# A change to a kernel

A Trainium2 kernel in raw Bass. Each change is traced through the code before it is run; then its result is given, and at the end why.

## The kernel

This version passes the check below. Parts that the changes do not touch are left out, as marked.

~~~python
from contextlib import ExitStack
import concourse.bass as bass
from concourse import mybir
F32 = mybir.dt.float32
F32R = mybir.dt.float32r
ALU = mybir.AluOpType
ACT = mybir.ActivationFunctionType
AX = mybir.AxisListType
P = 128
def f(ap):
    return ap.bitcast(F32)
def newton_rsqrt(e, nc, x, y0, a, out, step):
    sem, n = step
    e.scalar_tensor_tensor(a, x, -0.5, y0, ALU.mult, ALU.mult).then_inc(sem, 1)
    e.wait_ge(sem, n + 1)
    e.tensor_tensor(a, a, y0, ALU.mult).then_inc(sem, 1)
    e.wait_ge(sem, n + 2)
    return e.scalar_tensor_tensor(out, a, 1.5, y0, ALU.add, ALU.mult)
def self_attention(nc, x, Wq, bq, Wk, bk, Wv, bv, x1):
    B, S, E = x.shape
    D, H = Wq.shape[1:]
    G = Wk.shape[2]
    R = H // G
    C = E // P
    DG = D * G
    TPB = S // P
    with ExitStack() as ctx:
        def sb(name, shape, dt=F32):
            return ctx.enter_context(nc.sbuf_tensor(name, shape, dt))
        def sem(name):
            return ctx.enter_context(nc.semaphore(name))
# ... lines 32 to 47 left out
        tr = [ctx.enter_context(nc.psum_tensor(f"a_tr{i}", [P, C, P], F32)) for i in range(TPB)]
        pq = [ctx.enter_context(nc.psum_tensor(f"a_pq{i}", [P, 512], F32)) for i in range(TPB)]
# ... lines 50 to 78 left out
        def _(e):
            e.dma_start(w_raw[:], Wq.rearrange("(c p) d h -> p c (d h)", p=P)).then_inc(s_w, 16)
            e.dma_start(w[:, :, DG:2 * DG], Wk.rearrange("(c p) d g -> p c (d g)", p=P)).then_inc(s_w, 16)
            e.dma_start(w[:, :, 2 * DG:], Wv.rearrange("(c p) d g -> p c (d g)", p=P)).then_inc(s_w, 16)
            e.dma_start(b_raw[:], bq.rearrange("(o d) h -> o (d h)", o=1)).then_inc(s_w, 16)
            e.dma_start(bias[:, DG:2 * DG], bk.rearrange("(o d) g -> o (d g)", o=1)).then_inc(s_w, 16)
            e.dma_start(bias[:, 2 * DG:], bv.rearrange("(o d) g -> o (d g)", o=1)).then_inc(s_w, 16)
            with e.Fori(0, B) as b:
                for t in range(TPB):
                    e.wait_ge(s_st[t], 16 * b + 16)
                    e.dma_start(xt[:, t, :], x[bass.ds(b, 1), t * P:(t + 1) * P, :]
                                .rearrange("o p e -> (o p) e")).then_inc(s_x[t], 16)
                for t in range(TPB):
                    e.wait_ge(s_x1, TPB * b + t + 1)
                    e.dma_start(x1[bass.ds(b, 1), t * P:(t + 1) * P, :]
                                .rearrange("o p e -> (o p) e"), xt[:, t, :]).then_inc(s_st[t], 16)
            for t in range(TPB):
                e.wait_ge(s_st[t], 16 * B + 16)
        @block.gpsimd
        def _(e):
            for t in range(TPB):
                e.sem_inc(s_st[t], 16)
            e.memset(ones[:], 1.0).then_inc(s_cst, 1)
            e.memset(ident[:], 0.0).then_inc(s_cst, 1)
            e.wait_ge(s_cst, 2)
            e.affine_select(out=ident[:], in_=ident[:], compare_op=ALU.not_equal, fill=1.0, base=0,
                            pattern=[[-1, P]], channel_multiplier=1).then_inc(s_cst, 1)
            with e.Fori(0, B) as b:
                for t in range(TPB):
                    e.wait_ge(s_qkv, TPB * b + t + 1)
                    q = qkv[:, t, 0:DG].rearrange("p (d g) -> p d g", g=G)
                    k = qkv[:, t, DG:2 * DG].rearrange("p (e g) -> p e g", g=G)
                    e.tensor_tensor(prod[:, t, :].rearrange("p (d e g) -> p d e g", d=D, e=D),
                                    q.unsqueeze(2).to_broadcast([P, D, D, G]),
                                    k.unsqueeze(1).to_broadcast([P, D, D, G]), ALU.mult).then_inc(s_p1, 1)
                for t in range(TPB):
                    e.wait_ge(s_pr, TPB * b + t + 1)
                    v = qkv[:, t, 2 * DG:].rearrange("p (e g) -> p g e", g=G)
                    e.tensor_tensor(prod[:, t, :].rearrange("p (d g e) -> p d g e", d=D, g=G),
                                    sc[:, t].unsqueeze(2).to_broadcast([P, D, G, D]),
                                    v.unsqueeze(1).to_broadcast([P, D, G, D]), ALU.mult).then_inc(s_p2, 1)
        @block.tensor
        def _(e):
            e.wait_ge(s_cst, 3)
            e.wait_ge(s_wr, 2)
            e.wait_ge(s_w, 96)
            with e.Fori(0, B) as b:
                for t in range(TPB):
                    e.wait_ge(s_x[t], 16 * b + 16)
                    for c in range(C):
                        ins = e.transpose(tr[t][:, c, :], xt[:, t, c * P:(c + 1) * P], ident[:])
                    ins.then_inc(s_tr, 1)
                for t in range(TPB):
                    e.wait_ge(s_xT, TPB * b + t + 1)
                    for c in range(C):
                        e.matmul(pq[t][:, 0:3 * DG], xT[:, t, c, :], w[:, c, :], start=(c == 0), stop=False)
                    e.matmul(pq[t][:, 0:3 * DG], ones[:], bias[:], start=False, stop=True).then_inc(s_pq, 1)
        @block.scalar
        def _(e):
            e.preload_act_table_set("natural_log_exp_and_others")
            with e.Fori(0, B) as b:
                for t in range(TPB):
                    n = TPB * b + t + 1
                    e.wait_ge(s_tr, n)
                    e.activation(xT[:, t], tr[t][:], ACT.Copy).then_inc(s_xT, 1)
                for t in range(TPB):
                    n = TPB * b + t + 1
                    e.wait_ge(s_pq, n)
                    e.activation(qkv[:, t, :], pq[t][:, 0:3 * DG], ACT.Copy).then_inc(s_qkv, 1)
                for t in range(TPB):
                    n = TPB * b + t + 1
                    e.wait_ge(s_sh, n)
                    e.activation(sc[:, t], sc[:, t], ACT.Exp, scale=float(D) ** -0.5).then_inc(s_ex, 1)
                for t in range(TPB):
                    n = TPB * b + t + 1
                    e.wait_ge(s_va, n)
                    e.activation(rs[:, t, 1:2], rs[:, t, 0:1], ACT.Ln).then_inc(s_ln, 1)
                    e.wait_ge(s_ln, n)
                    e.activation(rs[:, t, 2:3], rs[:, t, 1:2], ACT.Exp, scale=-0.5).then_inc(s_y0, 1)
# ... lines 158 to 163 left out
                def scores(t):
                    n = TPB * b + t + 1
                    e.wait_ge(s_p1, n)
                    e.reduce_sum(sc[:, t], prod[:, t, :].rearrange("p (d e g) -> p d e g", d=D, e=D), AX.X)\
                        .then_inc(s_sc, 1)
                    e.wait_ge(s_sc, n)
                    e.reduce_max(stat[:, t, 0, :], sc[:, t], AX.X).then_inc(s_mx, 1)
                    e.wait_ge(s_mx, n)
                    e.tensor_tensor(sc[:, t], sc[:, t], stat[:, t, 0, :].unsqueeze(2).to_broadcast([P, D, D]),
                                    ALU.subtract).then_inc(s_sh, 1)
# ... lines 174 to 209 left out
START, MID, TURN, LAST = "start", "mid", "turn", "last"
def cross_attention(nc, ctx_in, Wq, Wk, Wv, Wo, qw, kw, x1, y_out):
    B, L, E = ctx_in.shape
    S = x1.shape[1]
    HD = P
    KVH = Wk.shape[1] // HD
    GR = Wq.shape[1] // HD // KVH
    C = E // P
    TPB = S // P
    NK = L + S
    NJ = -(-NK // P)
    TAIL = NK - (NJ - 1) * P
    NKP = NJ * P
    NQ = GR * TPB
    CH = [(c * 512, min(512, NK - c * 512)) for c in range(-(-NK // 512))]
    CH = [(o, n + n % 2) for o, n in CH]
    SETS = [list(range(4 * s, min(4 * s + 4, NJ))) for s in range(-(-NJ // 4))]
    assert TPB == 2 and GR == 4 and C == 4 and len(CH) == 4 and len(SETS) == 4 and NQ == 8
    SPLIT = 1024
    H1 = 8
    EPS = 1e-6
    X_IN_STEP = {i: [n for n in range(NJ) if n * (NQ - 1) // NJ + 1 == i] for i in range(1, NQ)}
    def ring_order(kind):
        order = []
        if kind == START:
            order += [("X", n) for n in range(NJ)]
        else:
            for i in range(1, NQ):
                order += [("T", i - 1, s) for s in range(4)]
                if kind == TURN:
                    order += [("X", n) for n in X_IN_STEP[i]]
            order += [("T", NQ - 1, s) for s in range(4)]
        if kind == LAST:
            return order + [("O", 0), ("O", 1)]
        order += [("KT", 0), ("KT", 1), ("Q", 0), ("Q", 1), ("QT", 0), ("QT", 1), ("KT", 2)]
        if kind != START:
            order += [("O", 0)]
        order += [("KT", 3)]
        if kind != START:
            order += [("O", 1)]
        return order
    RING = {k: ring_order(k) for k in (START, MID, TURN, LAST)}
    HI = {k: [x for x in v if x[0] in ("X", "T", "KT", "QT")] for k, v in RING.items()}
    assert len(RING[MID]) % 3 == 0 and len(RING[TURN]) % 3 == 0
    class Unit:
        def __init__(self, kind, b, h):
            self.kind, self.b, self.h = kind, b, h
            self.u = -1 if kind == START else b * KVH + h
            def before(table):
                if kind == START:
                    return 0
                per_batch = (KVH - 1) * len(table[MID]) + len(table[TURN])
                return len(table[START]) + b * per_batch + h * len(table[MID])
            self.ring0, self.hi0 = before(RING), before(HI)
        def ring(self, *label):
            return self.ring0 + RING[self.kind].index(label) + 1
        def hi(self, *label):
            return self.hi0 + HI[self.kind].index(label) + 1
        def bank(self, *label):
            first = 0 if self.kind == START else len(RING[START])
            return (first + RING[self.kind].index(label)) % 3
        def has_next(self):
            return self.kind != LAST
    def units(e, body):
        body(Unit(START, 0, 0))
        with e.Fori(0, B - 1) as b:
            with e.Fori(0, KVH - 1) as h:
                body(Unit(MID, b, h))
            body(Unit(TURN, b, KVH - 1))
        with e.Fori(0, KVH - 1) as h:
            body(Unit(MID, B - 1, h))
        body(Unit(LAST, B - 1, KVH - 1))
    with ExitStack() as ctx:
        def sb(name, shape, dt=F32):
            return ctx.enter_context(nc.sbuf_tensor(name, shape, dt))
        def sem(name):
            return ctx.enter_context(nc.semaphore(name))
        def pair(name, shape):
            return sb(name + "_hi", shape, F32R), sb(name + "_lo", shape, F32R)
# ... lines 289 to 309 left out
        S_ps = ctx.enter_context(nc.psum_tensor("S_ps", [P, 4 * 512], F32))
        ring_ps = [ctx.enter_context(nc.psum_tensor(f"ring{i}", [P, 512], F32)) for i in range(3)]
        OT_ps = ctx.enter_context(nc.psum_tensor("OT_ps", [P, 512], F32))
# ... lines 313 to 321 left out
        s_full = sem("ring_full")
        s_free = sem("ring_free")
        s_hi = sem("ring_hi_copied")
        s_sc = sem("scores_full")
        s_max = sem("chunk_max")
# ... lines 327 to 335 left out
        s_kv = sem("KV_full")
        s_sq = sem("squares")
# ... lines 338 to 342 left out
        s_nat = sem("rows_normed")
        s_vh = sem("V_hi_copied")
        s_vl = sem("V_lo_copied")
        block = ctx.enter_context(nc.Block())
        def target(label, bank):
            ps = ring_ps[bank][:]
            if label[0] == "T":
                _, i, s = label
                n, q = len(SETS[s]), (i % TPB) * P
                return (ps[:, 0:n * P].rearrange("p (j q) -> p j q", q=P),
                        PT_hi[:, 4 * s:4 * s + n, q:q + P], PT_lo[:, 4 * s:4 * s + n, q:q + P])
            if label[0] == "KT":
                n = len(SETS[label[1]]) * P
                at = label[1] * 512
                return ps[:, 0:n], KT_hi[:, at:at + n], KT_lo[:, at:at + n]
            if label[0] == "QT":
                q = label[1] * P
                return (ps.rearrange("p (h q) -> p h q", q=P), QT_hi[:, :, q:q + P], QT_lo[:, :, q:q + P])
            n = label[1]
            rows = P if n < NJ - 1 else TAIL
            return (ps.rearrange("p (c k) -> p c k", k=P)[:, :, 0:rows],
                    kvT_hi[:, :, n * P:n * P + rows], kvT_lo[:, :, n * P:n * P + rows])
        JOBS = [("KV", 0), ("KV", 1), ("Q", 0), ("Q", 1), ("KV", 2), ("KV", 3)]
        OUT = {("KV", g): ("KT", g) for g in range(4)} | {("Q", t): ("QT", t) for t in range(TPB)}
        def job_no(U, job):
            return 6 * (U.u + 1) + JOBS.index(job) + 1
        def job_source(U, job):
            if job[0] == "Q":
                return ring_ps[U.bank(*job)][:].rearrange("p (h d) -> p h d", d=HD)
            g = job[1]
            a = 4 * (g % 2)
            return KV_ps[:, a:a + len(SETS[g]), 0:HD]
        def v_source(g):
            a = 4 * (g % 2)
            return KV_ps[:, a:a + len(SETS[g]), HD:2 * HD]
        def weights_split(U, n):
            return 2 * n if U.kind == START else 2 * (3 + 5 * U.u + n)
        @block.sync
        def _(e):
# ... lines 382 to 388 left out
            def body(U):
# ... lines 390 to 393 left out
                if U.has_next():
# ... lines 395 to 399 left out
                    for a in range(2):
                        free(1 + a)
                        e.dma_start(stage[:].rearrange("p (c n) -> p c n", c=2),
                                    wq[:, 2 * a:2 * a + 2, bass.ts(h, GR * HD)]).then_inc(s_wd, 16)
                    job = 3
                if U.kind != START:
                    for a in range(2):
                        free(job + a)
                        e.dma_start(stage[:].rearrange("p (c n) -> p c n", c=2),
                                    wo[:, bass.ds(U.h * GR + 2 * a, 2), :]).then_inc(s_wd, 16)
                if U.kind in (TURN, LAST):
                    e.wait_ge(s_free, U.ring("O", 1))
                    e.dma_start(y_out[bass.ds(U.b, 1)].rearrange("o (t p) e -> p (o t) e", p=P), y[:])\
                        .then_inc(s_yd, 16)
# ... lines 414 to 419 left out
        def _(e):
# ... lines 421 to 429 left out
            def body(U):
# ... lines 431 to 434 left out
                else:
                    e.wait_ge(s_full, U.ring0)
                def split(src, hi, lo, loads):
                    nonlocal dmas, n
                    dmas = dmas + 16 * loads
                    e.wait_ge(s_wd, dmas)
                    e.tensor_tensor(hi, src, one[:].unsqueeze(2).to_broadcast(list(src.shape)), ALU.mult).then_inc(s_ws, 1)
                    e.wait_ge(s_ws, weights_split(U, n) + 1)
                    e.tensor_tensor(lo, src, f(hi), ALU.subtract).then_inc(s_ws, 1)
                    n += 1
                if U.has_next():
# ... lines 446 to 455 left out
        def _(e):
            e.wait_ge(s_id, 2)
            e.wait_ge(s_pad, 3)
            def three(out, l_hi, l_lo, r_hi, r_lo, first, last):
                e.matmul(out, l_hi, r_hi, start=first, stop=False)
                e.matmul(out, l_hi, r_lo, start=False, stop=False)
                return e.matmul(out, l_lo, r_hi, start=False, stop=last)
            def body(U):
                u = U.u
                def take(*label):
                    if not (U.kind == START and RING[START].index(label) < 3):
                        e.wait_ge(s_free, U.ring(*label) - 3)
                    return ring_ps[U.bank(*label)][:]
                def rows_in(n):
                    before = 0 if U.kind == START else (U.b + 1) * len(range(n % 2, NJ, 2))
                    e.wait_ge(s_xd[n % 2], 16 * (before + n // 2 + 1))
                    ps = take("X", n)
                    rows = P if n < NJ - 1 else TAIL
                    for c in range(C):
                        ins = e.transpose(ps[:, c * P:c * P + rows], nat[0:rows, n % 2, c, :],
                                          ident[0:rows, 0:rows])
                    ins.then_inc(s_full, 1)
                def scores(i, c):
                    at, n = CH[c]
                    g, q = i % NQ // TPB, (i % TPB) * P
                    if i == NQ:
                        if c == 0:
                            e.wait_ge(s_free, U.ring("KT", 1))
                            e.wait_ge(s_free, U.ring("QT", 1))
                            e.wait_ge(s_nat, job_no(U, ("KV", 2)))
                            e.wait_ge(s_vl, 4 * (u + 1) + 3)
                        elif c == 2:
                            e.wait_ge(s_free, U.ring("KT", 2))
                            e.wait_ge(s_nat, job_no(U, ("KV", 3)))
                            e.wait_ge(s_vl, 4 * (u + 1) + 4)
                        elif c == 3:
                            e.wait_ge(s_free, U.ring("KT", 3))
                    elif c <= 1:
                        e.wait_ge(s_exp, 2 * (NQ * u + i - 1) + 1 + c)
                    three(S_ps[:, c * 512:c * 512 + n], QT_hi[:, g, q:q + P], QT_lo[:, g, q:q + P],
                          KT_hi[:, at:at + n], KT_lo[:, at:at + n], True, True).then_inc(s_sc, 1)
                def turn(i, s):
                    if s == 0:
                        e.wait_ge(s_pn, NQ * u + i + 1)
                        e.wait_ge(s_pa, NQ * u + i + 1)
                    ps = take("T", i, s)
                    for k, j in enumerate(SETS[s]):
                        ins = e.transpose(ps[:, k * P:(k + 1) * P], prob[:, i % 2, j * P:(j + 1) * P], ident[:])
                    ins.then_inc(s_full, 1)
                def pv(g, js):
                    for j in js:
                        if j == 0:
                            e.wait_ge(s_ol, GR * u + g + 1)
                        if j % 4 == 0:
                            e.wait_ge(s_free, U.ring("T", TPB * g + 1, j // 4))
                        ins = three(OT_ps[:, 0:TPB * P], V_hi[:, j, :], V_lo[:, j, :],
                                    PT_hi[:, j, :], PT_lo[:, j, :], j == 0, j == NJ - 1)
                    if js[-1] == NJ - 1:
                        ins.then_inc(s_of, 1)
                def kv(g, ks):
                    if ks[0] == SETS[g][0]:
                        if g == 0:
                            e.wait_ge(s_ws, weights_split(U, 1))
                        if g < 2:
                            if U.kind == START:
                                e.wait_ge(s_free, NJ)
                            else:
                                e.wait_ge(s_exp, 2 * NQ * (u + 1))
                                if U.kind == TURN:
                                    e.wait_ge(s_free, U.ring("X", NJ - 1))
                        else:
                            e.wait_ge(s_nat, job_no(U, ("KV", g - 2)))
                            e.wait_ge(s_vl, 4 * (u + 1) + g - 1)
                    for j in ks:
                        out = KV_ps[:, 4 * (g % 2) + j % 4, :]
                        for c in range(C):
                            ins = three(out, kvT_hi[:, c, j * P:(j + 1) * P], kvT_lo[:, c, j * P:(j + 1) * P],
                                        Wkv_hi[:, c, :], Wkv_lo[:, c, :], c == 0, c == C - 1)
                    if ks[-1] == SETS[g][-1]:
                        ins.then_inc(s_kv, 1)
                def queries(t):
                    if t == 0:
                        e.wait_ge(s_ws, weights_split(U, 3))
                    ps = take("Q", t)
                    for c in range(C):
                        ins = three(ps, kvT_hi[:, c, t * P:(t + 1) * P], kvT_lo[:, c, t * P:(t + 1) * P],
                                    Wq_hi[:, c, :], Wq_lo[:, c, :], c == 0, c == C - 1)
                    ins.then_inc(s_full, 1)
                def rows_out(job):
                    e.wait_ge(s_nat, job_no(U, job))
                    ps = take(*OUT[job])
                    n = GR if job[0] == "Q" else len(SETS[job[1]])
                    for k in range(n):
                        ins = e.transpose(ps[:, k * P:(k + 1) * P], nat[:, JOBS.index(job) % 2, k, :], ident[:])
                    ins.then_inc(s_full, 1)
                def output(t):
                    if t == 0:
                        e.wait_ge(s_ws, weights_split(U, 5 if U.has_next() else 2))
                        e.wait_ge(s_ol, GR * (u + 1) + 1)
                    ps = take("O", t)
                    for g in range(GR):
                        ins = three(ps, OT_hi[:, g, t * P:(t + 1) * P], OT_lo[:, g, t * P:(t + 1) * P],
                                    Wo_hi[:, g, :], Wo_lo[:, g, :], g == 0, g == GR - 1)
                    ins.then_inc(s_full, 1)
                first_half, rest = list(range(H1)), list(range(H1, NJ))
                if U.kind == START:
                    for n in range(NJ):
                        rows_in(n)
                    for g in range(2):
                        kv(g, SETS[g])
                        rows_out(("KV", g))
                else:
                    for i in range(1, NQ):
# ... lines 569 to 579 left out
                        else:
# ... lines 581 to 585 left out
                            turn(i - 1, 3)
                        if U.kind == TURN:
                            for n in X_IN_STEP[i]:
                                rows_in(n)
                    i = NQ - 1
                    if U.has_next():
                        kv(0, SETS[0][0:2])
                    turn(i, 0)
                    turn(i, 1)
                    if U.has_next():
                        kv(0, SETS[0][2:4])
                    turn(i, 2)
                    turn(i, 3)
                    if U.has_next():
                        kv(1, SETS[1])
                        rows_out(("KV", 0))
                    pv(GR - 1, first_half + rest)
                    if U.has_next():
                        rows_out(("KV", 1))
                if U.has_next():
                    queries(0)
                    queries(1)
                    kv(2, SETS[2])
                    rows_out(("Q", 0))
                    rows_out(("Q", 1))
                    kv(3, SETS[3])
                    rows_out(("KV", 2))
                    scores(NQ, 0)
                    scores(NQ, 1)
                if U.kind != START:
                    output(0)
                if U.has_next():
                    rows_out(("KV", 3))
                    scores(NQ, 2)
                    scores(NQ, 3)
                if U.kind != START:
                    output(1)
            units(e, body)
        @block.scalar
        def _(e):
            e.preload_act_table_set("natural_log_exp_and_others")
            e.wait_ge(s_pad, 3)
            def body(U):
                u = U.u
                def load_rows(n):
                    rows = P if n < NJ - 1 else TAIL
                    b = 0 if U.kind == START else U.b + 1
                    if n < TPB:
                        src = x1[bass.ds(b, 1), n * P:n * P + rows, :]
                    else:
                        src = ctx_in[bass.ds(b, 1), (n - TPB) * P:(n - TPB) * P + rows, :]
                    if n >= 2:
                        e.wait_ge(s_full, U.ring("X", n - 2))
                    elif U.kind != START:
                        e.wait_ge(s_full, U.ring0)
                    e.dma_start(nat[0:rows, n % 2].rearrange("p c d -> p (c d)"),
                                src.rearrange("o p e -> (o p) e")).then_inc(s_xd[n % 2], 16)
                def hi(*label):
                    ps, dst, _ = target(label, U.bank(*label))
                    e.wait_ge(s_full, U.ring(*label))
                    if label[0] == "QT":
                        e.activation(dst, ps, ACT.Copy, scale=qkw[:, 2:3]).then_inc(s_hi, 1)
                    else:
                        e.activation(dst, ps, ACT.Copy).then_inc(s_hi, 1)
                    if label[0] == "X" and label[1] + 2 < NJ:
                        load_rows(label[1] + 2)
                def norm(i):
                    e.wait_ge(s_ri, NQ * u + i + 1)
                    p = prob[:, i % 2, SPLIT:NK]
                    e.activation(p, p, ACT.Copy, scale=rinv[:, i % 2, 1:2]).then_inc(s_pa, 1)
                def exps(i, half):
                    at, to = ((0, 512), (512, NK))[half]
                    if half == 0:
                        e.wait_ge(s_nm, NQ * u + i + 1)
                    if half == 0 and i != 1 and U.kind != START:
                        e.wait_ge(s_full, U.ring("T", i - 2, 3))
                    e.activation(prob[:, i % 2, at:to], S_ps[:, at:to], ACT.Exp, bias=nm[:, i % 2:i % 2 + 1],
                                 accum_out=rsum[:, i % 2, half:half + 1]).then_inc(s_exp, 1)
                def out_hi(g):
                    e.wait_ge(s_of, GR * u + g + 1)
                    e.activation(OT_hi[:, g, :], OT_ps[:, 0:TPB * P], ACT.Copy).then_inc(s_oh, 1)
                def squares(job):
                    no = JOBS.index(job)
                    n = job_no(U, job)
                    if job[0] == "Q":
                        e.wait_ge(s_full, U.ring(*job))
                    else:
                        e.wait_ge(s_kv, 4 * (u + 1) + job[1] + 1)
                    if no >= 2:
                        e.wait_ge(s_full, U.ring(*OUT[JOBS[no - 2]]))
                    src = job_source(U, job)
                    k = src.shape[1]
                    e.activation(nat[:, no % 2, 0:k, :], src, ACT.Square).then_inc(s_sq, 1)
                    e.wait_ge(s_ms, n)
                    e.activation(nrm[:, 2, 0:k], nrm[:, 1, 0:k], ACT.Ln).then_inc(s_ln, 1)
                    e.wait_ge(s_ln, n)
                    e.activation(nrm[:, 3, 0:k], nrm[:, 2, 0:k], ACT.Exp, scale=-0.5).then_inc(s_y0, 1)
                def v_hi(g):
                    e.wait_ge(s_nat, job_no(U, ("KV", g)))
                    if g < 2 and U.kind != START:
                        e.wait_ge(s_of, GR * (u + 1))
                    e.activation(V_hi[:, 4 * g:4 * g + len(SETS[g]), :], v_source(g), ACT.Copy).then_inc(s_vh, 1)
                if U.kind == START:
                    load_rows(0)
                    load_rows(1)
                    for n in range(NJ):
                        hi("X", n)
                    e.wait_ge(s_w, 1)
                    for g in range(2):
                        squares(("KV", g))
                        hi("KT", g)
                    v_hi(0)
                    v_hi(1)
                else:
                    if U.kind == TURN:
                        load_rows(0)
                        load_rows(1)
                    norm(0)
                    for i in range(1, NQ):
                        hi("T", i - 1, 0)
                        hi("T", i - 1, 1)
                        if i % 2 == 0:
                            hi("T", i - 1, 2)
                            exps(i, 0)
                            exps(i, 1)
                            hi("T", i - 1, 3)
                            norm(i)
                        else:
                            exps(i, 0)
                            exps(i, 1)
                            hi("T", i - 1, 2)
                            norm(i)
                            hi("T", i - 1, 3)
                        if i % 2 and i >= 3:
                            out_hi((i - 3) // 2)
                        if U.kind == TURN:
                            for n in X_IN_STEP[i]:
                                hi("X", n)
                    i = NQ - 1
                    hi("T", i, 0)
                    hi("T", i, 1)
                    if U.has_next():
                        squares(("KV", 0))
                    hi("T", i, 2)
                    hi("T", i, 3)
                    if U.has_next():
                        squares(("KV", 1))
                        hi("KT", 0)
                    out_hi(GR - 1)
                    if U.has_next():
                        v_hi(0)
                        v_hi(1)
                        hi("KT", 1)
                if U.has_next():
                    squares(("Q", 0))
                    squares(("Q", 1))
                    hi("QT", 0)
                    hi("QT", 1)
                    squares(("KV", 2))
                    v_hi(2)
                    hi("KT", 2)
                    squares(("KV", 3))
                    v_hi(3)
                    hi("KT", 3)
                    exps(NQ, 0)
                    exps(NQ, 1)
            units(e, body)
        @block.vector
        def _(e):
            e.wait_ge(s_qkw, 32)
            e.scalar_tensor_tensor(qkw[:, 2:3], qkw[:, 0:1], float(HD) ** -0.5, qkw[:, 1:2],
                                   ALU.mult, ALU.mult).then_inc(s_w, 1)
            e.wait_ge(s_w, 1)
            e.wait_ge(s_pad, 3)
            def body(U):
                u = U.u
                def lo(*label):
                    ps, hi, dst = target(label, U.bank(*label))
                    e.wait_ge(s_hi, U.hi(*label))
                    if label[0] == "QT":
                        e.scalar_tensor_tensor(dst, ps, qkw[:, 2:3], f(hi), ALU.mult, ALU.subtract)\
                            .then_inc(s_free, 1)
                    else:
                        e.tensor_tensor(dst, ps, f(hi), ALU.subtract).then_inc(s_free, 1)
                def chunk_max(i, k):
                    at, to, c = ((0, 1024, 1), (1024, 1536, 2), (1536, NK, 3))[k]
                    e.wait_ge(s_sc, 4 * (NQ * u + i) + c + 1)
                    e.reduce_max(pm[:, i % 2, k:k + 1], S_ps[:, at:to], AX.X).then_inc(s_max, 1)
                def negate(i):
                    e.wait_ge(s_max, 3 * (NQ * u + i + 1))
                    e.tensor_reduce(nm[:, i % 2:i % 2 + 1], pm[:, i % 2, :], AX.X, ALU.max, negate=True)\
                        .then_inc(s_nm, 1)
                def norm_rows(i):
                    e.wait_ge(s_ri, NQ * u + i + 1)
                    p = prob[:, i % 2, 0:SPLIT]
                    e.tensor_scalar(p, p, rinv[:, i % 2, 1:2], None, ALU.mult).then_inc(s_pn, 1)
                def reciprocal(i):
# ... lines 783 to 786 left out
                    e.reciprocal(rinv[:, i % 2, 1:2], rinv[:, i % 2, 0:1]).then_inc(s_ri, 1)
                def out_lo(g):
                    e.wait_ge(s_oh, GR * u + g + 1)
                    e.tensor_tensor(OT_lo[:, g, :], OT_ps[:, 0:TPB * P], f(OT_hi[:, g, :]), ALU.subtract)\
                        .then_inc(s_ol, 1)
                def norm(job):
                    no = JOBS.index(job)
                    n = job_no(U, job)
                    src = job_source(U, job)
                    k = src.shape[1]
                    rows = nat[:, no % 2, 0:k, :]
                    e.wait_ge(s_sq, n)
                    e.reduce_sum(nrm[:, 0, 0:k], rows, AX.X).then_inc(s_ss, 1)
                    e.wait_ge(s_ss, n)
                    e.tensor_scalar(nrm[:, 1, 0:k], nrm[:, 0, 0:k], 1.0 / HD, EPS, ALU.mult, ALU.add)\
                        .then_inc(s_ms, 1)
                    e.wait_ge(s_y0, n)
                    newton_rsqrt(e, nc, nrm[:, 1, 0:k], nrm[:, 3, 0:k], nrm[:, 4, 0:k], nrm[:, 5, 0:k],
                                 (s_nw, 3 * n - 3)).then_inc(s_nw, 1)
                    e.wait_ge(s_nw, 3 * n)
                    e.tensor_tensor(rows, src, nrm[:, 5, 0:k].unsqueeze(2).to_broadcast([P, k, HD]),
                                    ALU.mult).then_inc(s_nat, 1)
                    if job[0] == "Q":
                        e.wait_ge(s_nat, n)
                        e.sem_inc(s_free, 1)
                def v_lo(g):
                    e.wait_ge(s_vh, 4 * (u + 1) + g + 1)
                    at = slice(4 * g, 4 * g + len(SETS[g]))
                    e.tensor_tensor(V_lo[:, at, :], v_source(g), f(V_hi[:, at, :]), ALU.subtract)\
                        .then_inc(s_vl, 1)
                def add_output(t):
                    e.wait_ge(s_full, U.ring("O", t))
                    if t == 0:
                        e.wait_ge(s_yd, 32 * U.b + 16)
                    e.tensor_tensor(y[:, t, :], y[:, t, :], ring_ps[U.bank("O", t)][:], ALU.add)\
                        .then_inc(s_free, 1)
                if U.kind == START:
                    for n in range(NJ):
                        lo("X", n)
                    for g in range(2):
                        norm(("KV", g))
                        lo("KT", g)
                    v_lo(0)
                    v_lo(1)
                else:
                    norm_rows(0)
                    for i in range(1, NQ):
                        chunk_max(i, 0)
                        if i % 2 == 0:
                            lo("T", i - 1, 0)
                        chunk_max(i, 1)
                        chunk_max(i, 2)
                        negate(i)
                        if i % 2:
                            lo("T", i - 1, 0)
                        lo("T", i - 1, 1)
                        if i % 2 == 0:
                            lo("T", i - 1, 2)
                        reciprocal(i)
                        norm_rows(i)
                        if i % 2:
                            lo("T", i - 1, 2)
                        lo("T", i - 1, 3)
                        if i % 2 and i >= 3:
                            out_lo((i - 3) // 2)
                        if U.kind == TURN:
                            for n in X_IN_STEP[i]:
                                lo("X", n)
                    i = NQ - 1
                    lo("T", i, 0)
                    lo("T", i, 1)
                    if U.has_next():
                        norm(("KV", 0))
                    lo("T", i, 2)
                    lo("T", i, 3)
                    if U.has_next():
                        norm(("KV", 1))
                        lo("KT", 0)
                    out_lo(GR - 1)
                    if U.has_next():
                        v_lo(0)
                        v_lo(1)
                        lo("KT", 1)
                if U.has_next():
                    norm(("Q", 0))
                    norm(("Q", 1))
                    lo("QT", 0)
                    lo("QT", 1)
                    norm(("KV", 2))
                    v_lo(2)
                    lo("KT", 2)
                    norm(("KV", 3))
                    v_lo(3)
                    if U.kind != START:
                        add_output(0)
                    chunk_max(NQ, 0)
                    lo("KT", 3)
                    chunk_max(NQ, 1)
                    chunk_max(NQ, 2)
                    negate(NQ)
                    if U.kind != START:
                        add_output(1)
                    reciprocal(NQ)
                else:
                    add_output(0)
                    add_output(1)
            units(e, body)
def feed_forward(nc, y_in, Wr, rb, eb, out):
    B, S, E = y_in.shape
    NE = Wr.shape[0]
    C = E // P
    TPB = S // P
    TOP = 8
    with ExitStack() as ctx:
        def sb(name, shape, dt=F32):
            return ctx.enter_context(nc.sbuf_tensor(name, shape, dt))
        def sem(name):
            return ctx.enter_context(nc.semaphore(name))
        N = B * TPB
        def first_norm(n):
            return max(2 * n - 1, 0)
        def last_norm(n):
            return min(2 * n + 2, 2 * N - 1)
# ... lines 910 to 926 left out
        tr = [ctx.enter_context(nc.psum_tensor(f"f_tr{i}", [P, 512], F32)) for i in range(2)]
        lg = [ctx.enter_context(nc.psum_tensor(f"f_lg{i}", [P, 512], F32)) for i in range(2)]
        tw = [ctx.enter_context(nc.psum_tensor(f"f_tw{i}", [P, 512], F32)) for i in range(2)]
        mx = [ctx.enter_context(nc.psum_tensor(f"f_mx{i}", [P, 512], F32)) for i in range(2)]
# ... lines 931 to 958 left out
        def _(e):
            e.dma_start(y[:, 0, :], yv[:, 0, :]).then_inc(s_y[0], 16)
            e.dma_start(wr[:], Wr).then_inc(s_w, 16)
            e.dma_start(ebs[:], eb).then_inc(s_w, 16)
            e.dma_start(rbs[:], rb.rearrange("(o n) -> o n", o=1)).then_inc(s_w, 16)
            for n in range(1, N):
                e.dma_start(y[:, n, :], yv[:, n, :]).then_inc(s_y[n], 16)
            for n in range(N):
                e.wait_ge(s_ou, n + 1)
                e.dma_start(ov[:, n, :], z[:, n, :]).then_inc(s_st, 16)
            e.wait_ge(s_st, 16 * N)
        @block.gpsimd
        def _(e):
            e.memset(ones[:], 1.0).then_inc(s_c, 1)
            e.memset(ident[:], 0.0).then_inc(s_c, 1)
            e.wait_ge(s_c, 2)
            e.affine_select(out=ident[:], in_=ident[:], compare_op=ALU.not_equal, fill=1.0, base=0,
                            pattern=[[-1, P]], channel_multiplier=1).then_inc(s_c, 1)
        @block.tensor
        def _(e):
            e.wait_ge(s_c, 3)
            e.wait_ge(s_w, 48)
            for c in range(C):
                ins = e.transpose(tw[0][:, c * NE:(c + 1) * NE], wr[:, c * P:(c + 1) * P], ident[0:NE, 0:NE])
            ins.then_inc(s_wt, 1)
            e.wait_ge(s_wc, 1)
            def logits(n):
                e.wait_ge(s_x2, n + 1)
                for c in range(C):
                    ins = e.transpose(tr[n % 2][:, c * P:(c + 1) * P], y[:, n, c * P:(c + 1) * P], ident[:])
                ins.then_inc(s_tr, 1)
                e.wait_ge(s_xT, n + 1)
                for c in range(C):
                    e.matmul(lg[n % 2][:, 0:NE], xT[:, n % 2, c, :], wrT[:, c, :], start=(c == 0), stop=False)
                e.matmul(lg[n % 2][:, 0:NE], ones[:], rbs[:], start=False, stop=True).then_inc(s_lg, 1)
            def mix(n):
                e.wait_ge(s_tk, 2 * n + 2)
                e.transpose(tw[n % 2][0:NE, 0:P], rest[:, n, :], ident[:]).then_inc(s_tw, 1)
                e.wait_ge(s_tc, n + 1)
                e.matmul(mx[n % 2][:], wT[:, n % 2, :], ebs[:], start=True, stop=True).then_inc(s_mx, 1)
            for n in range(N + 1):
                if n >= 1:
                    mix(n - 1)
                if n < N:
                    if n >= 2:
                        e.wait_ge(s_z, n - 1)
                    logits(n)
        @block.scalar
        def _(e):
            e.preload_act_table_set("natural_log_exp_and_others")
            e.wait_ge(s_wt, 1)
            e.activation(wrT[:], tw[0][:, 0:C * NE].rearrange("p (c n) -> p c n", n=NE), ACT.Copy)\
                .then_inc(s_wc, 1)
            def rsqrt(k, n):
                e.wait_ge(s_va, k + 1)
                e.activation(rs[:, n, 1:2], rs[:, n, 0:1], ACT.Ln).then_inc(s_ln, 1)
                e.wait_ge(s_ln, k + 1)
                e.activation(rs[:, n, 2:3], rs[:, n, 1:2], ACT.Exp, scale=-0.5).then_inc(s_y0, 1)
            for n in range(N + 1):
                if n < N:
                    rsqrt(first_norm(n), n)
                if n >= 1:
                    m = n - 1
                    e.wait_ge(s_tw, m + 1)
                    e.activation(wT[:, m % 2, :], tw[m % 2][0:NE, 0:P], ACT.Copy).then_inc(s_tc, 1)
                if n < N:
                    e.wait_ge(s_tr, n + 1)
                    e.activation(xT[:, n % 2].rearrange("p c k -> p (c k)"), tr[n % 2][:], ACT.Copy)\
                        .then_inc(s_xT, 1)
                if n >= 1:
                    rsqrt(last_norm(n - 1), n - 1)
                if n < N:
                    e.wait_ge(s_nm, n + 1)
                    e.activation(ex[:, n, :], lg[n % 2][:, 0:NE], ACT.Exp, bias=soft[:, n, 0:1],
                                 accum_out=soft[:, n, 1:2]).then_inc(s_ex, 1)
# ... lines 1034 to 1084 left out
def decoder_layer(nc, x, ctx_4096, sWq, sbq, sWk, sbk, sWv, sbv, xWq, xWk, xWv, xWo, xqw, xkw,
                  Wr, rb, eb, out):
    x1 = nc.dram_tensor("x1_scratch", x.shape, F32, kind="Internal").ap()
    x2 = nc.dram_tensor("x2_scratch", x.shape, F32, kind="Internal").ap()
# ... lines 1089 to 1091 left out
_INS = ["x", "ctx_4096", "L0_attn_Wq", "L0_attn_bq", "L0_attn_Wk", "L0_attn_bk", "L0_attn_Wv", "L0_attn_bv",
        "L0_xattn_Wq", "L0_xattn_Wk", "L0_xattn_Wv", "L0_xattn_Wo", "L0_xattn_q_norm_w",
        "L0_xattn_k_norm_w", "L0_ffn_router_weight", "L0_ffn_router_bias", "L0_ffn_expert_bias"]
def kernel(**inputs):
# ... lines 1096 to 1101 left out
    for name in _INS:
        a = _np.ascontiguousarray(inputs[name])
        arrays[f"in_{name}"] = a
        args.append(nc.dram_tensor(f"in_{name}", a.shape, _mybir.dt.from_np(a.dtype), kind="ExternalInput").ap())
    out = nc.dram_tensor("out_0", inputs["x"].shape, _mybir.dt.float32, kind="ExternalOutput").ap()
# ... lines 1107 to 1110 left out
~~~

## The check

Each version is built for the chip and then run in the instruction-level simulator with its race detector on. The run must end, and the outputs must be finite and agree with the reference within bounds. A version can fail by a data race, a semaphore race, a deadlock, NaN or inf, wrong values, a read of memory that it has not written, or a refusal by the build. The simulator fills memory that was never written with NaN and refuses most reads of bytes that still belong to an earlier tile.

## Change 1, to the kernel above

~~~diff
--- before.py
+++ after.py
@@ -241,13 +241,9 @@
             order += [("T", NQ - 1, s) for s in range(4)]
         if kind == LAST:
             return order + [("O", 0), ("O", 1)]
-        order += [("KT", 0), ("KT", 1), ("Q", 0), ("Q", 1), ("QT", 0), ("QT", 1), ("KT", 2)]
-        if kind != START:
-            order += [("O", 0)]
-        order += [("KT", 3)]
-        if kind != START:
-            order += [("O", 1)]
-        return order
+        order += [("KT", 0), ("KT", 1), ("Q", 0), ("KT", 2), ("QT", 0), ("Q", 1), ("KT", 3), ("O", 0),
+                  ("QT", 1), ("O", 1)]
+        return [x for x in order if kind != START or x[0] != "O"]
     RING = {k: ring_order(k) for k in (START, MID, TURN, LAST)}
     HI = {k: [x for x in v if x[0] in ("X", "T", "KT", "QT")] for k, v in RING.items()}
     assert len(RING[MID]) % 3 == 0 and len(RING[TURN]) % 3 == 0
@@ -362,7 +358,7 @@
             rows = P if n < NJ - 1 else TAIL
             return (ps.rearrange("p (c k) -> p c k", k=P)[:, :, 0:rows],
                     kvT_hi[:, :, n * P:n * P + rows], kvT_lo[:, :, n * P:n * P + rows])
-        JOBS = [("KV", 0), ("KV", 1), ("Q", 0), ("Q", 1), ("KV", 2), ("KV", 3)]
+        JOBS = [("KV", 0), ("KV", 1), ("KV", 2), ("Q", 0), ("KV", 3), ("Q", 1)]
         OUT = {("KV", g): ("KT", g) for g in range(4)} | {("Q", t): ("QT", t) for t in range(TPB)}
         def job_no(U, job):
             return 6 * (U.u + 1) + JOBS.index(job) + 1
@@ -480,8 +476,7 @@
                     g, q = i % NQ // TPB, (i % TPB) * P
                     if i == NQ:
                         if c == 0:
-                            e.wait_ge(s_free, U.ring("KT", 1))
-                            e.wait_ge(s_free, U.ring("QT", 1))
+                            e.wait_ge(s_free, U.ring("QT", 0))
                             e.wait_ge(s_nat, job_no(U, ("KV", 2)))
                             e.wait_ge(s_vl, 4 * (u + 1) + 3)
                         elif c == 2:
@@ -497,6 +492,7 @@
                 def turn(i, s):
                     if s == 0:
                         e.wait_ge(s_pn, NQ * u + i + 1)
+                    if s == SPLIT // 512:
                         e.wait_ge(s_pa, NQ * u + i + 1)
                     ps = take("T", i, s)
                     for k, j in enumerate(SETS[s]):
@@ -548,15 +544,16 @@
                     for k in range(n):
                         ins = e.transpose(ps[:, k * P:(k + 1) * P], nat[:, JOBS.index(job) % 2, k, :], ident[:])
                     ins.then_inc(s_full, 1)
-                def output(t):
-                    if t == 0:
+                def output(t, gs):
+                    if (t, gs[0]) == (0, 0):
                         e.wait_ge(s_ws, weights_split(U, 5 if U.has_next() else 2))
                         e.wait_ge(s_ol, GR * (u + 1) + 1)
-                    ps = take("O", t)
-                    for g in range(GR):
+                    ps = take("O", t) if gs[0] == 0 else ring_ps[U.bank("O", t)][:]
+                    for g in gs:
                         ins = three(ps, OT_hi[:, g, t * P:(t + 1) * P], OT_lo[:, g, t * P:(t + 1) * P],
                                     Wo_hi[:, g, :], Wo_lo[:, g, :], g == 0, g == GR - 1)
-                    ins.then_inc(s_full, 1)
+                    if gs[-1] == GR - 1:
+                        ins.then_inc(s_full, 1)
                 first_half, rest = list(range(H1)), list(range(H1, NJ))
                 if U.kind == START:
                     for n in range(NJ):
@@ -597,29 +594,37 @@
                     turn(i, 2)
                     turn(i, 3)
                     if U.has_next():
-                        kv(1, SETS[1])
-                        rows_out(("KV", 0))
+                        kv(1, SETS[1][0:2])
                     pv(GR - 1, first_half + rest)
                     if U.has_next():
+                        kv(1, SETS[1][2:4])
+                        rows_out(("KV", 0))
+                if U.has_next():
+                    kv(2, SETS[2])
+                    if U.kind != START:
                         rows_out(("KV", 1))
-                if U.has_next():
                     queries(0)
-                    queries(1)
-                    kv(2, SETS[2])
-                    rows_out(("Q", 0))
-                    rows_out(("Q", 1))
                     kv(3, SETS[3])
                     rows_out(("KV", 2))
+                    rows_out(("Q", 0))
+                    queries(1)
                     scores(NQ, 0)
                     scores(NQ, 1)
+                heads = list(range(GR))
                 if U.kind != START:
-                    output(0)
+                    output(0, heads[:2])
                 if U.has_next():
                     rows_out(("KV", 3))
+                if U.kind != START:
+                    output(0, heads[2:])
+                if U.has_next():
                     scores(NQ, 2)
+                    rows_out(("Q", 1))
                     scores(NQ, 3)
                 if U.kind != START:
-                    output(1)
+                    output(1, heads)
+                if U.has_next():
+                    e.wait_ge(s_free, U.ring("QT", 1))
             units(e, body)
         @block.scalar
         def _(e):
@@ -676,12 +681,16 @@
                     src = job_source(U, job)
                     k = src.shape[1]
                     e.activation(nat[:, no % 2, 0:k, :], src, ACT.Square).then_inc(s_sq, 1)
+                    if job[0] == "KV" and job[1] > 0:
+                        v_hi(job[1])
                     e.wait_ge(s_ms, n)
                     e.activation(nrm[:, 2, 0:k], nrm[:, 1, 0:k], ACT.Ln).then_inc(s_ln, 1)
                     e.wait_ge(s_ln, n)
                     e.activation(nrm[:, 3, 0:k], nrm[:, 2, 0:k], ACT.Exp, scale=-0.5).then_inc(s_y0, 1)
                 def v_hi(g):
-                    e.wait_ge(s_nat, job_no(U, ("KV", g)))
+                    e.wait_ge(s_kv, 4 * (u + 1) + g + 1)
+                    if g == 0:
+                        e.wait_ge(s_nat, job_no(U, ("KV", 0)))
                     if g < 2 and U.kind != START:
                         e.wait_ge(s_of, GR * (u + 1))
                     e.activation(V_hi[:, 4 * g:4 * g + len(SETS[g]), :], v_source(g), ACT.Copy).then_inc(s_vh, 1)
@@ -691,16 +700,15 @@
                     for n in range(NJ):
                         hi("X", n)
                     e.wait_ge(s_w, 1)
-                    for g in range(2):
-                        squares(("KV", g))
-                        hi("KT", g)
+                    squares(("KV", 0))
                     v_hi(0)
-                    v_hi(1)
+                    hi("KT", 0)
+                    squares(("KV", 1))
+                    hi("KT", 1)
                 else:
                     if U.kind == TURN:
                         load_rows(0)
                         load_rows(1)
-                    norm(0)
                     for i in range(1, NQ):
                         hi("T", i - 1, 0)
                         hi("T", i - 1, 1)
@@ -728,27 +736,25 @@
                         squares(("KV", 0))
                     hi("T", i, 2)
                     hi("T", i, 3)
-                    if U.has_next():
-                        squares(("KV", 1))
-                        hi("KT", 0)
                     out_hi(GR - 1)
                     if U.has_next():
                         v_hi(0)
-                        v_hi(1)
+                        squares(("KV", 1))
+                        hi("KT", 0)
+                if U.has_next():
+                    squares(("KV", 2))
+                    if U.kind != START:
                         hi("KT", 1)
-                if U.has_next():
                     squares(("Q", 0))
+                    hi("KT", 2)
+                    hi("QT", 0)
+                    squares(("KV", 3))
                     squares(("Q", 1))
-                    hi("QT", 0)
+                    hi("KT", 3)
                     hi("QT", 1)
-                    squares(("KV", 2))
-                    v_hi(2)
-                    hi("KT", 2)
-                    squares(("KV", 3))
-                    v_hi(3)
-                    hi("KT", 3)
                     exps(NQ, 0)
                     exps(NQ, 1)
+                    norm(NQ)
             units(e, body)
         @block.vector
         def _(e):
@@ -800,6 +806,8 @@
                     e.wait_ge(s_ss, n)
                     e.tensor_scalar(nrm[:, 1, 0:k], nrm[:, 0, 0:k], 1.0 / HD, EPS, ALU.mult, ALU.add)\
                         .then_inc(s_ms, 1)
+                    if job[0] == "KV" and job[1] > 0:
+                        v_lo(job[1])
                     e.wait_ge(s_y0, n)
                     newton_rsqrt(e, nc, nrm[:, 1, 0:k], nrm[:, 3, 0:k], nrm[:, 4, 0:k], nrm[:, 5, 0:k],
                                  (s_nw, 3 * n - 3)).then_inc(s_nw, 1)
@@ -823,15 +831,16 @@
                 if U.kind == START:
                     for n in range(NJ):
                         lo("X", n)
-                    for g in range(2):
-                        norm(("KV", g))
-                        lo("KT", g)
+                    norm(("KV", 0))
                     v_lo(0)
-                    v_lo(1)
+                    lo("KT", 0)
+                    norm(("KV", 1))
+                    lo("KT", 1)
                 else:
-                    norm_rows(0)
                     for i in range(1, NQ):
                         chunk_max(i, 0)
+                        if i % 2 == 0:
+                            lo("T", i - 2, 3)
                         if i % 2 == 0:
                             lo("T", i - 1, 0)
                         chunk_max(i, 1)
@@ -846,7 +855,8 @@
                         norm_rows(i)
                         if i % 2:
                             lo("T", i - 1, 2)
-                        lo("T", i - 1, 3)
+                        if i % 2 == 0 or i == NQ - 1:
+                            lo("T", i - 1, 3)
                         if i % 2 and i >= 3:
                             out_lo((i - 3) // 2)
                         if U.kind == TURN:
@@ -859,34 +869,32 @@
                         norm(("KV", 0))
                     lo("T", i, 2)
                     lo("T", i, 3)
-                    if U.has_next():
-                        norm(("KV", 1))
-                        lo("KT", 0)
                     out_lo(GR - 1)
                     if U.has_next():
                         v_lo(0)
-                        v_lo(1)
+                        norm(("KV", 1))
+                        lo("KT", 0)
+                if U.has_next():
+                    norm(("KV", 2))
+                    if U.kind != START:
                         lo("KT", 1)
-                if U.has_next():
                     norm(("Q", 0))
+                    lo("KT", 2)
+                    lo("QT", 0)
+                    norm(("KV", 3))
+                    chunk_max(NQ, 0)
                     norm(("Q", 1))
-                    lo("QT", 0)
-                    lo("QT", 1)
-                    norm(("KV", 2))
-                    v_lo(2)
-                    lo("KT", 2)
-                    norm(("KV", 3))
-                    v_lo(3)
-                    if U.kind != START:
-                        add_output(0)
-                    chunk_max(NQ, 0)
                     lo("KT", 3)
                     chunk_max(NQ, 1)
                     chunk_max(NQ, 2)
                     negate(NQ)
                     if U.kind != START:
+                        add_output(0)
+                    lo("QT", 1)
+                    if U.kind != START:
                         add_output(1)
                     reciprocal(NQ)
+                    norm_rows(NQ)
                 else:
                     add_output(0)
                     add_output(1)
~~~

### Trace

1. Hunks in order.
- `ring_order` tail: KT0, KT1, Q0, KT2, QT0, Q1, KT3, O0, QT1, O1, with the O entries dropped for START.
- `JOBS` order: changes `nat` slots and `job_no`.
- Tensor `scores`: waits for QT0 instead of KT1 and QT1.
- `turn`: the `s_pa` wait moves to s == 2.
- `output(t, gs)`: split by heads. The PE body tail is reordered and a final wait on QT1 is added.
- Scalar: `v_hi` moves inside `squares` and waits for `s_kv`. `norm(0)` moves to the previous unit as `norm(NQ)`.
- Vector: `v_lo` moves inside `norm` and `norm_rows(0)` becomes `norm_rows(NQ)`. `lo("T", i - 1, 3)` is deferred for odd i below 7. The tail is reordered.

2. Constants. NK = L + S is not given in numbers, but `len(CH) == 4` and `len(SETS) == 4` force NJ into 13..16. RING[TURN] holds 32 T + NJ X + 10 = 42 + NJ entries, and the assert requires a multiple of 3, so NJ = 15. RING[MID] = 42 also passes. `X_IN_STEP` from n*7//15+1 gives step 1: n = 0,1,2; step 2: 3,4; step 3: 5,6; step 4: 7,8; step 5: 9,10; step 6: 11,12; step 7: 13,14.

3. Does the tail keep ring order? Vector increments `s_free` in the order norm KV1 then lo KT0, lo KT1, norm Q0, lo KT2, lo QT0, norm Q1, lo KT3, add O0, lo QT1, add O1. That equals the new list. PE's `s_full` increments: KT0, KT1, Q0 (queries 0), KT2, QT0, Q1, then O0's first heads without an increment, KT3, O0's increment, QT1, O1. These match. O0 is taken before KT3: it is tail position 8, and its wait asks for position 5 (QT0), whose bank it reuses. KT3 sits in a different bank. Closed by `if gs[-1] == GR - 1:`.

4. `nat` slots. Job numbers are KV0 0, KV1 1, KV2 2, Q0 3, KV3 4, Q1 5. Squares for KV3 writes slot 0 and waits for `s_full` at OUT[JOBS[2]] = KT2. Q1 writes slot 1 after QT0 is full. KV2 waits for KT0, and Q0 waits for KT1. In the TURN unit `load_rows` waits for `U.ring0`, which includes the previous QT1 and O1. Closed by `e.wait_ge(s_full, U.ring(*OUT[JOBS[no - 2]]))`.

5. Can the tail deadlock? PE `kv(2)` asks for nat of KV0 and V_lo 0. Scalar runs `v_hi(0)` right after `out_hi(3)`, and vector runs `v_lo(0)` after `out_lo(3)`, both before KV1. `kv(3)` asks for KV1's nat and `v_lo(1)`, both inside `norm(("KV", 1))`. Vector's `chunk_max(NQ, 0)` precedes `norm(("Q", 1))`; it needs scores 0 and 1, which need QT0 freed, KV2's nat and V_lo 2, all earlier on vector. `queries(1)` waits for `s_free` at Q0, which is also earlier. `v_hi(2)` waits for `s_kv` only; V_hi for group 2 was last read by pv(3), and the KV2 matmuls follow pv(3) on PE. No cycle is found.

6. The moved norms. `reciprocal(NQ)` gives `s_ri` NQ*u+8 according to the printed call site; its first lines are left out. `norm(NQ)` waits for NQ*u+8+1 = NQ*(u+1)+1.
That needs checking: at i = 0 of unit u+1 the old wait was NQ*(u+1)+0+1, the same number. For u = -1, NQ*(-1)+8+1 = 1, and `reciprocal(NQ)` is the first increment, giving 1. The reciprocal count is therefore NQ*u+9, not +8. `s_pn` and `s_pa` keep one increment per tile. For T with s == 2, columns 1024 onward start at `SPLIT`, so the later `s_pa` wait matches the data read.

7. Deferred `lo("T", i - 1, 3)` in MID. i = 1 skips T(0,3); i = 2 runs chunk_max(2,0), lo T(0,3), lo T(1,0). i = 3 skips T(2,3), done at i = 4. i = 5 skips T(4,3), done at i = 6. i = 7 runs T(6,3). In MID nothing that increments `s_free` comes between the skip and the deferred call, so ring order holds.

8. The same in TURN. Does anything come between? Yes: `for n in X_IN_STEP[i]: lo("X", n)` still runs at the end of odd i. `ring_order` puts T(i-1,3) before those X entries, and PE and scalar still follow the ring. Only vector frees X first, and `s_free` is a plain count.

9. Step i = 3 with numbers. Let T(2,3) have one-based ring number r in bank k. X5 is r+1, X6 is r+2, and T(3,0) is r+3, also bank k. After lo T(2,2) `s_free` is r-1. Vector skips T(2,3), and lo X5 raises the count to r. PE's `take("T", 3, 0)` waits for `s_free` >= (r+3)-3 = r, so it is released by X5 while T(2,3) has not been read by vector. Its other wait for s == 0, `s_pn` at i = 3, was met by `norm_rows(3)` before the X calls. Vector reads bank k in lo T(2,3) only at i = 4, after `chunk_max(4, 0)`.

10. Does another wait order PE behind that read? `scores(4, c)` waits for `s_exp` of tile 3, which is older. `rows_in` waits for `s_xd` and the same count. pv waits concern T(1,·) at this point, and T(3,·) comes after turn 3. `scores(5, 0)` waits for exps of tile 4, hence for `negate(4)`, but belongs to the following step. The PE lines 569 to 585 are partly left out, but no printed helper waits for lo T(2,3) before turn(3,0). The PE transpose and the vector read of bank k are unordered. The Trainium skill's PSUM page also says that a TensorE write and a VectorE read of one bank and quadrant at once is a collision.

11. Step i = 1 is worse in values: X0, X1, X2 are r+1..r+3, so X2 overwrites T(0,3)'s bank. Vector's lo X2 waits for `s_hi` of X2, so PE's X2 write certainly precedes lo T(0,3). PT_lo for set 3 then becomes X data minus PT_hi: finite and wrong, but ordered.

12. Does TURN run? It lies in `with e.Fori(0, B - 1)`, so it runs when B >= 2. B's value is not printed; the batch loops suggest more than one.

13. Weighing. The reordered tail closes on its waits. The TURN unit has two effects: certain wrong PT_lo at step 1, visible only in the final comparison, and unordered accesses to a ring bank at steps 3 and 5, which the race detector meets while running. The forecast is a data race on a ring PSUM bank between PE's transpose for T(3,0) and vector's late lo T(2,3), with wrong values as second choice.

Verdict before the run: it fails with a data race (chance of passing: 4 in 100).

### Result

The version failed with a data race.

~~~text
PsumBankConflict: PSUM bank conflict (core 0): DVE READ(ring0) and the earlier PE WRITE(ring0) both use PSUM bank 4, partitions 0-31, and nothing orders them: the earlier instruction is PE instruction #5064 and engine DVE is only synchronized with PE instructions through #5060.
Prior Instruction I-2502 :  PE Matmult out=[dt.float32@ring0_set+384:[[512, 128], [1, 128]]] in=[dt.float32@ident_set:[[128, 128], [1, 128]], dt.float32@prob_set+2304:[[3840, 128], [1, 128]]] start_tensor_calc=True stop_tensor_calc=True is_transpose=True tile_size=(128, 128) tile_position=(0, 0)  update:S[ring_full]++1
Current Instruction I-7100 : DVE TensorTensor wait:S[ring_hi_copied]>=R[DVE_tmp_7097] out=[dt.float32r@PT_lo_set+3072:[[3840, 128], [256, 3], [1, 128]]] in=[dt.float32@ring0_set:[[512, 128], [1, 384]], dt.float32@PT_hi_set+3072:[[3840, 128], [256, 3], [1, 128]]] op=AluOpType.subtract  update:S[ring_free]++1
~~~

## Trying a fix

Step 9 found this: the DVE read at `PT_lo_set+3072` is `lo("T", 2, 3)`, and PE #5064, reading `prob_set+2304`, is the last transpose of T(3,0). Both use `ring0`. TURN must free T before X; restoring that order also mends steps 1 and 5.

~~~diff
--- before.py
+++ after.py
@@ -840,5 +840,5 @@
                     for i in range(1, NQ):
                         chunk_max(i, 0)
-                        if i % 2 == 0:
+                        if i % 2 == 0 and U.kind != TURN:
                             lo("T", i - 2, 3)
                         if i % 2 == 0:
@@ -856,5 +856,5 @@
                         if i % 2:
                             lo("T", i - 1, 2)
-                        if i % 2 == 0 or i == NQ - 1:
+                        if i % 2 == 0 or i == NQ - 1 or U.kind == TURN:
                             lo("T", i - 1, 3)
                         if i % 2 and i >= 3:
~~~

In TURN each T(i-1,3) is read and freed once, before that step's X entries, so the `s_free` count again follows the ring. MID and LAST keep the deferral, which has no X between. Increment totals stay unchanged. The remaining risk is a second fault in the TURN tail or LAST, which the stopped run had not reached; their printed waits close, so a pass is likely. Chance of passing: 88 in 100.

The patched version passed the check.

The run confirms the repair: with the T entries of TURN freed before its X entries again, `s_free` follows the ring, and this cures the fault. No chip ran it. Both hunks ran together. The patch gives up the deferral in TURN.

## Why change 1 failed

`s_free` counts releases without naming a bank, so each must come in ring order unless another wait keeps the next write to that bank behind the read; this follows from `U.ring(*label) - 3` and is borne out by the message. Before the change, the unconditional `lo("T", i - 1, 3)` ahead of the X calls protected the bank. A chip can be harmed: the Trainium skill's PSUM page makes a simultaneous PE write and DVE read of one bank and quadrant a collision, and a later read gets replaced data.

The trace in hindsight. The forecast was right, by the real cause. Steps 8 and 9 decided it.

Step 3 lists norm KV1 among the `s_free` increments. Only a Q norm makes one, through `e.sem_inc(s_free, 1)`, and the ring order that the step found still holds.

Step 6 first wrote "`reciprocal(NQ)` gives `s_ri` NQ*u+8". The value is NQ*u+9, as the same step then corrected.

Step 12 left open whether TURN runs. The message settles it: in MID, T(3,0) is r+1 and so in another bank, so the reported pair needs the X entries, and B is at least 2.

Step 10 rested partly on left-out PE lines. The message confirms that nothing ordered the reported pair.

Step 11's second fault, X2 over T(0,3), holds by the code: X2 is r+3. It was not run to a comparison. The patched version does not have it, since TURN again reads T(0,3) before the X entries.

To carry over. When a release of a shared ring is deferred and the semaphore only counts, check in each unit kind that no later entry's release runs before it, or that another wait still orders the next write to its bank after its read. Entries that only some kinds have at that place, here X after the T entries of a step in TURN, can free a bank that is still unread.
